# A change to a kernel

A Trainium2 kernel in raw Bass for eight cores. Each change is traced through the code before it is run; then its result is given, and at the end why.

## The inputs

From the reference program:

~~~python
kernel_name = 'mk_xattn_ffn_d2_seqx_r8_8f30dc'
~~~

The reference program's inputs, by name, type and shape, before any split over the cores:

~~~text
x: float32 [8, 128, 512]
ctx_4096: float32 [8, 128, 512]
mask_Bx1x4096_ff1: float32 [8, 1, 512]
mask_1x1xSxS2_ff0: float32 [1, 1, 128, 128]
L0_xattn_Wq: float32 [64, 128]
L0_xattn_bq: float32 [64]
L0_xattn_Wk: float32 [64, 128]
L0_xattn_bk: float32 [64]
L0_xattn_Wv: float32 [64, 128]
L0_xattn_bv: float32 [64]
L0_xattn_Wo: float32 [128, 64]
L0_xattn_bo: float32 [128]
L0_ffn_w_gate: float32 [1376, 512]
L0_ffn_w_up: float32 [1376, 512]
L0_ffn_w_down: float32 [512, 1376]
L1_xattn_Wq: float32 [4096, 512]
L1_xattn_Wk: float32 [1024, 512]
L1_xattn_Wv: float32 [1024, 512]
L1_xattn_Wo: float32 [512, 4096]
L1_xattn_q_norm_w: float32 [128]
L1_xattn_k_norm_w: float32 [128]
L1_ffn_w12: float32 [1024, 512]
L1_ffn_b12: float32 [1024]
L1_ffn_w3: float32 [512, 512]
L1_ffn_b3: float32 [512]
~~~

## The kernel

This version passes the check below. Parts that the changes do not touch are left out, as marked.

~~~python
from contextlib import ExitStack
import concourse.bass as bass
from concourse import mybir
F32 = mybir.dt.float32
FR = mybir.dt.float32r
ACT = mybir.ActivationFunctionType
ALU = mybir.AluOpType
AX_X = mybir.AxisListType.X
CORES = 8
P = 128
D = 512
KC = D // P
EPS = 1e-5
H0, DH0 = 8, 8
E0 = H0 * DH0
STACK = 32
NPATCH = D // P
MASKED = -1e30
# ... lines 19 to 22 left out
STREAM = (["k0", "k1", "v0", "g0", "u0", "g1", "u1", "d0", "g2", "u2", "d1", "d2", "v1", "q0", "q1"]
          + [n for g in range(2, KVH) for n in ([f"q{g}"] + [f"o{g - 3}"] * (g > 2))]
          + [f"o{g}" for g in range(KVH - 3, KVH)] + ["G", "U", "D"])
AT = {name: i for i, name in enumerate(STREAM)}
WHOLE = ("k0", "k1", "v0", "v1")
WIDTH = {"g2": LASTW, "u2": LASTW}
PARTS = {"d2": -(-LASTW // P)}
STAGES = 13
def used(name):
    return AT[name] + 1
def turned_parts(n):
    return n + 1 + (n >= NBLK - 1)
DOWN = ["d0", "d1", "d2"]
GATE = ["g0", "g1", "g2"]
UP = ["u0", "u1", "u2"]
# ... lines 38 to 43 stand in the diff
def build(nc, A, out):
    with ExitStack() as ctx:
        def alloc(stack):
            return lambda name, shape, dt=F32: stack.enter_context(nc.sbuf_tensor(name, shape, dt))
        ps = ctx.enter_context(nc.psum_tensor("ps", [P, 8, 512], F32))
        g_ = alloc(ctx)
        stage = g_("stage", [P, STAGES, KC, D])
        x = g_("x", [P, D])
        xn = g_("xn", [P, D])
        hT = g_("hT", [P, KC, P])
# ... lines 54 to 60 stand in the diff
        k_raw = g_("k_raw", [P, KVH, HD])
        k_norm = g_("k_norm", [P, KVH, HD])
        kT = g_("kT", [P, KVH, P])
        v = g_("v", [P, KVH, HD])
        ksum = g_("ksum", [P, KVH])
        kvar = g_("kvar", [P, KVH])
        krstd = g_("krstd", [P, KVH])
        norm_w = g_("norm_w", [P, 3])
        ones = g_("ones", [1, P])
        ones_r = g_("ones_r", [1, P], FR)
# ... lines 71 to 106 stand in the diff
            bias_in = a_("bias_in", [1, 3 * D])
            bias_hi = a_("bias_hi", [1, 3 * D], FR)
            bias_lo = a_("bias_lo", [1, 3 * D], FR)
            silu = a_("silu", [P, 2, D])
            gated = a_("gated", [P, 2, D])
            gT = a_("gT", [P, 2, KC, P])
# ... lines 113 to 116 left out
            qvar = a_("qvar", [P, GROUP])
            rq = a_("rq", [P, GROUP])
            prob = a_("prob", [P, 2, GROUP, P])
            negmax = a_("negmax", [P, 2, GROUP])
            den = a_("den", [P, 2, GROUP])
# ... lines 122 to 135 stand in the diff
            s_done masked_ready negmax_ready exp_ready rden_ready pn_ready p_turned pT_ready
            pv_done oT_ready
# ... lines 138 to 152 stand in the diff
            return AT[name] % STAGES
        def chunk_in(eng, name):
            eng.wait_ge(w_in[slot_of(name)], 16 * (AT[name] // STAGES + 1))
        block = ctx.enter_context(nc.Block())
# ... lines 157 to 165 stand in the diff
                if c >= STAGES:
                    sp.wait_ge(S["chunk_used"], c - STAGES + 1)
# ... lines 168 to 207 stand in the diff
            pool.wait_ge(S["kvar_ready"], 1)
            V.tensor_tensor(krstd[:], kvar[:], neghalf[:], ALU.pow).then_inc(S["krstd_ready"], 1)
            pool.wait_ge(S["krstd_ready"], 1)
            V.tensor_tensor(k_norm[:], k_raw[:], krstd[:].unsqueeze(2).broadcast_to([P, KVH, HD]), ALU.mult)\
             .then_inc(S["knorm_ready"], 1)
            ln_power(2)
            for s in range(STEPS):
# ... lines 215 to 217 left out
                if 1 <= s <= KVH:
                    g = s - 1
                    pool.wait_ge(S["rden_ready"], g + 1)
                    V.tensor_tensor(prob[:, g % 2], prob[:, g % 2],
                                    rden[:, g % 2].unsqueeze(2).broadcast_to([P, GROUP, P]), ALU.mult)\
                     .then_inc(S["pn_ready"], 1)
                if s in BIAS_STEPS:
                    i = BIAS_STEPS.index(s)
                    cols = slice(i * D, (i + 1) * D)
                    pool.wait_ge(S["bias_hi_ready"], i + 1)
                    V.tensor_tensor(bias_lo[:, cols], bias_in[:, cols], bias_hi[:, cols].bitcast(F32), ALU.subtract)\
                     .then_inc(S["bias_lo_ready"], 1)
            ln_power(3)
        @block.scalar
# ... lines 232 to 277 stand in the diff
                copy(hT[:], heads(LN_BANK)).then_inc(S["hT_ready"], 1)
            def gate(n, bank, w=D):
                act.wait_ge(S["chunk_used"], used(GATE[n]))
                wait(act, S["gated_ready"], n - 1)
                nc.scalar.activation(silu[:, n % 2, :w], ps[:, bank, :w], ACT.Silu).then_inc(S["silu_ready"], 1)
            def gated_evac(n, parts=KC, rows=P):
# ... lines 284 to 286 left out
                m = parts if rows == P else parts - 1
                last = copy(gT[:, n % 2, 0:m], heads(GT_BANK)[:, 0:m])
                if rows < P:
                    last.then_inc(S["gT_ready"], 1)
                    last = copy(gT[:rows, n % 2, m], heads(GT_BANK)[:rows, m])
                last.then_inc(S["gT_ready"], 1)
# ... lines 293 to 300 left out
            for n in range(2):
                act.wait_ge(S["kT_done"], n + 1)
                nc.scalar.activation(kT[:, 4 * n:4 * n + 4], heads(KT_BANKS[n]), ACT.Copy, scale=norm_w[:, 2:3])\
# ... lines 304 to 306 left out
            for s in range(STEPS):
                if 1 <= s <= KVH:
                    g = s - 1
                    act.wait_ge(S["q_turned"], g + 1)
                    wait(act, S["s_done"], g - 1)
                    copy(qT[:, g % 2], heads(QT_BANK)).then_inc(S["qT_ready"], 1)
                if s < KVH:
                    act.wait_ge(S["chunk_used"], used(f"q{s}"))
                    wait(act, S["qsum_ready"], s)
                    nc.scalar.activation(q_sq[:], heads(s % 2), ACT.Square).then_inc(S["sq_ready"], 1)
                if s in BIAS_STEPS:
                    i = BIAS_STEPS.index(s)
                    cols = slice(i * D, (i + 1) * D)
                    act.wait_ge(S["att_in"], 32)
                    copy(bias_hi[:, cols], bias_in[:, cols]).then_inc(S["bias_hi_ready"], 1)
                    if s == BIAS_STEPS[-1]:
                        copy(ones_r[:], ones[:]).then_inc(S["bias_hi_ready"], 1)
                if 1 <= s <= KVH:
                    act.wait_ge(S["negmax_ready"], g + 1)
                    for h in range(GROUP):
                        e = nc.scalar.activation(prob[:, g % 2, h], prob[:, g % 2, h], ACT.Exp,
                                                 bias=negmax[:, g % 2, h:h + 1], accum_out=den[:, g % 2, h:h + 1])
                    e.then_inc(S["exp_ready"], 1)
                if 2 <= s <= KVH + 1:
# ... lines 331 to 334 left out
                    copy(oT[:, g % 2], heads(OT_BANK)).then_inc(S["oT_ready"], 1)
            ln_evac(3)
            for j in range(2):
                act.wait_ge(*((S["half_done"], 1) if j == 0 else (S["chunk_used"], used("G"))))
                nc.scalar.activation(silu[:, j, :HALF], ps[:, j, :HALF], ACT.Silu).then_inc(S["silu_ready"], 1)
                act.wait_ge(S["g_turned"], NBLK + j + 1)
                copy(gT[:, 0, 2 * j:2 * j + 2], heads(G1T_BANKS[j])[:, 0:2]).then_inc(S["gT_ready"], 1)
# ... lines 342 to 421 stand in the diff
                wait(dve, S["g_turned"], n - 1)
                V.tensor_tensor(gated[:, n % 2, :w], ps[:, bank, :w], silu[:, n % 2, :w], ALU.mult)\
                 .then_inc(S["gated_ready"], 1)
# ... lines 425 to 431 stand in the diff
            dve.wait_ge(S["ksum_ready"], 1)
            V.tensor_scalar(kvar[:], ksum[:], 1.0 / HD, EPS, ALU.mult, ALU.add).then_inc(S["kvar_ready"], 1)
            gate_up(1, 3)
            gate_up(2, 1, LASTW)
            add_to_x(DOWN_BANK, "d2")
            layer_norm(2)
            dve.wait_ge(S["att_in"], 32)
            for s in range(STEPS):
                if 2 <= s <= KVH + 1:
                    g = s - 2
                    dve.wait_ge(S["p_turned"], g + 1)
                    wait(dve, S["pv_done"], g - 1)
                    V.tensor_copy(pT[:, g % 2], heads(PT_BANK)).then_inc(S["pT_ready"], 1)
                if s < KVH:
                    dve.wait_ge(S["sq_ready"], s + 1)
                    V.tensor_reduce(qsum[:], q_sq[:], AX_X, ALU.add).then_inc(S["qsum_ready"], 1)
                    dve.wait_ge(S["qsum_ready"], s + 1)
                    wait(dve, S["rq_ready"], s)
                    V.tensor_scalar(qvar[:], qsum[:], 1.0 / HD, EPS, ALU.mult, ALU.add).then_inc(S["qvar_ready"], 1)
                if 1 <= s <= KVH:
                    g = s - 1
                    dve.wait_ge(S["s_done"], g + 1)
                    wait(dve, S["p_turned"], g - 1)
                    V.tensor_tensor(prob[:, g % 2], heads(S_BANK), mask1[:].unsqueeze(1).broadcast_to([P, GROUP, P]),
                                    ALU.add).then_inc(S["masked_ready"], 1)
                    dve.wait_ge(S["masked_ready"], g + 1)
                    V.tensor_reduce(negmax[:, g % 2], prob[:, g % 2], AX_X, ALU.max, negate=True)\
                     .then_inc(S["negmax_ready"], 1)
                if s < KVH:
                    dve.wait_ge(S["rq_ready"], s + 1)
                    wait(dve, S["q_turned"], s - 1)
                    V.tensor_tensor(q_norm[:, s % 2], heads(s % 2), rq[:].unsqueeze(2).broadcast_to([P, GROUP, HD]),
                                    ALU.mult).then_inc(S["qnorm_ready"], 1)
                if 1 <= s <= KVH:
                    dve.wait_ge(S["exp_ready"], g + 1)
                    V.reciprocal(rden[:, g % 2], den[:, g % 2]).then_inc(S["rden_ready"], 1)
            add_to_x(WO_BANK, f"o{KVH - 1}")
            layer_norm(3)
            for j in range(2):
                dve.wait_ge(S["silu_ready"], NBLK + j + 1)
                dve.wait_ge(*((S["half_done"], 2) if j == 0 else (S["chunk_used"], used("U"))))
                V.tensor_tensor(gated[:, j, :HALF], ps[:, 2 + j, :HALF], silu[:, j, :HALF], ALU.mult)\
                 .then_inc(S["gated_ready"], 1)
            add_to_x(DOWN_BANK, "D")
# ... lines 476 to 485 stand in the diff
                cols = cols or slice(0, w)
                last = T.matmul(o, src, stage[:rows, slot_of(name), p, cols], start=start, stop=stop)
                if p == PARTS.get(name, KC) - 1 and cols.stop == w:
                    last.then_inc(S["chunk_used"], 1)
                return last
            def kv(name, p):
                i = WHOLE.index(name)
                if p == 0:
# ... lines 494 to 503 stand in the diff
                for k in range(n):
# ... lines 505 to 595 stand in the diff
            def project(name, bank, parts=range(KC), start=True):
                w = WIDTH.get(name, D)
                for k in parts:
                    part(name, k, ps[:, bank, :w], hT[:, k], start and k == 0, k == KC - 1)
            def turn_gated(n, w=D):
# ... lines 601 to 603 left out
                for k in range(-(-w // P)):
                    cols = min(P, w - k * P)
                    last = T.transpose(heads(GT_BANK)[:cols, k], gated[:, n % 2, k * P:k * P + cols], ident[:])
                last.then_inc(S["g_turned"], 1)
            def down(n, start, stop, w=D):
                pe.wait_ge(S["gT_ready"], turned_parts(n))
                parts = -(-w // P)
                for k in range(parts):
                    rows = min(P, w - k * P)
                    part(DOWN[n], k, ps[:, DOWN_BANK], gT[:rows, n % 2, k],
                         start and k == 0, stop and k == parts - 1)
            ln_turn(1)
            kv("v0", 3)
# ... lines 617 to 620 left out
            pe.wait_ge(S["v_copied"], 1)
# ... lines 622 to 630 left out
            for n in range(2):
                turn(KT_BANKS[n], lambda h: k_norm[:, 4 * n + h]).then_inc(S["kT_done"], 1)
            down(2, False, True, LASTW)
            for p in range(3):
                kv("v1", p)
            pe.wait_ge(S["kT_copied"], 2)
            ln_turn(2)
            kv("v1", 3)
            ln_wait(2)
            for s in range(STEPS):
                def output(parts):
                    for h in parts:
                        part(f"o{s - 3}", h, ps[:, WO_BANK], oT[:, (s - 3) % 2, h],
                             s == 3 and h == 0, s == STEPS - 1 and h == GROUP - 1)
                if s < KVH:
                    project(f"q{s}", s % 2, range(KC if s == 1 else 2))
                if 1 <= s <= KVH:
                    g = s - 1
                    pe.wait_ge(S["qnorm_ready"], g + 1)
                    wait(pe, S["qT_ready"], g)
                    turn(QT_BANK, lambda h: q_norm[:, g % 2, h]).then_inc(S["q_turned"], 1)
                if s < KVH and s != 1:
                    project(f"q{s}", s % 2, range(2, KC))
                if 2 <= s <= KVH + 1:
                    g = s - 2
                    pe.wait_ge(S["pn_ready"], g + 1)
                    wait(pe, S["pT_ready"], g)
                    turn(PT_BANK, lambda h: prob[:, g % 2, h]).then_inc(S["p_turned"], 1)
                if s == STEPS - 1:
                    pe.wait_ge(S["bias_hi_ready"], 4)
                    pe.wait_ge(S["bias_lo_ready"], 3)
                    for bank, cols in ((0, slice(0, HALF)), (1, slice(HALF, D)), (2, slice(D, D + HALF)),
                                       (3, slice(D + HALF, 2 * D)), (DOWN_BANK, slice(2 * D, 3 * D))):
                        o = ps[:, bank, :cols.stop - cols.start]
                        T.matmul(o, ones_r[:], bias_hi[:, cols], start=True, stop=False)
                        T.matmul(o, ones_r[:], bias_lo[:, cols], start=False, stop=False)
# ... lines 667 to 670 left out
                if 1 <= s <= KVH:
                    g = s - 1
                    pe.wait_ge(S["qT_ready"], g + 1)
                    wait(pe, S["masked_ready"], g)
                    for h in range(GROUP):
                        last = T.matmul(heads(S_BANK)[:, h], qT[:, g % 2, h], kT[:, g], start=True, stop=True)
                    last.then_inc(S["s_done"], 1)
                if 3 <= s <= KVH:
                    output(range(2))
                if 2 <= s <= KVH + 1:
                    g = s - 2
                    if g == 0:
                        pe.wait_ge(S["v_copied"], 2)
                    pe.wait_ge(S["pT_ready"], g + 1)
                    wait(pe, S["oT_ready"], g)
                    T.matmul(ps[:, OT_BANK], v[:, g], pT[:, g % 2].rearrange("p h n -> p (h n)"), start=True, stop=True)\
# ... lines 687 to 691 left out
            def half_project(name, bank, j):
                for k in range(KC):
                    last = part(name, k, ps[:, bank, :HALF], hT[:, k], False, k == KC - 1,
                                slice(j * HALF, (j + 1) * HALF))
                if j == 0:
                    last.then_inc(S["half_done"], 1)
            def half_turn(j):
                pe.wait_ge(S["gated_ready"], NBLK + j + 1)
                for k in range(2):
                    last = T.transpose(heads(G1T_BANKS[j])[:, k], gated[:, j, k * P:(k + 1) * P], ident[:])
                last.then_inc(S["g_turned"], 1)
            def half_down(j):
                pe.wait_ge(S["gT_ready"], turned_parts(NBLK - 1) + j + 1)
                for k in range(2 * j, 2 * j + 2):
                    part("D", k, ps[:, DOWN_BANK], gT[:, 0, k], False, k == KC - 1)
# ... lines 707 to 714 left out
def kernel(**inputs):
# ... lines 716 to 719 left out
    def stack(w, group, parts):
        o = np.zeros((P,) + w.shape[1:], w.dtype)
        for h in range(4):
            for r in range(parts):
                at = STACK * h + DH0 * r
                o[at:at + DH0] = w[(4 * group + h) * DH0:(4 * group + h + 1) * DH0]
        return o
    wst = np.zeros((P, 4, P), np.float32)
    stack_col = np.zeros((P, 6), np.float32)
    mask_sel = np.zeros((1, P), np.float32)
    for grp in range(2):
        wst[:, 2 * grp] = stack(a["L0_xattn_Wk"], grp, 3).T
        wst[:, 2 * grp + 1] = stack(a["L0_xattn_Wq"], grp, 3).T
        stack_col[:, 2 * grp] = stack(a["L0_xattn_bk"], grp, 3)
        stack_col[:, 2 * grp + 1] = stack(a["L0_xattn_bq"], grp, 3)
        stack_col[3 * DH0::STACK, 2 * grp + 1] = 1.0
    for h in range(4):
        stack_col[STACK * h + DH0:STACK * h + 2 * DH0, 4] = -1.0
        stack_col[STACK * h + 2 * DH0:STACK * h + 3 * DH0, 5] = -1.0
    mask_sel[0, 3 * DH0::STACK] = 1.0
    wo0 = np.zeros((P, 2, P), np.float32)
# ... lines 741 to 776 left out
    for b in range(CORES):
        ctx = a["ctx_4096"][b]
# ... lines 779 to 786 left out
    A = {n[3:]: nc.dram_tensor(n, v.shape, mybir.dt.from_np(v.dtype), kind="ExternalInput").ap()
# ... lines 788 to 792 left out
~~~

## The check

Each version is built for the chip and then run in the instruction-level simulator with its race detector on. The run must end, and the outputs must be finite and agree with the reference within bounds. A version can fail by a data race, a semaphore race, a deadlock, NaN or inf, wrong values, a read of memory that it has not written, or a refusal by the build. The simulator fills memory that was never written with NaN and refuses most reads of bytes that still belong to an earlier tile. The race detector takes semaphore waits and drains, with what follows from them, as order. Queue order serves between TensorE's matmuls and transposes, except in the row-tile case below; on another engine it does not order a compute instruction's write after an earlier compute instruction's read, whatever the distance. It also counts as data races, when nothing orders them, two engines on one PSUM bank and 32-partition quadrant, reads included; two matmuls from different row tiles of one tiling mode into one bank and quadrant; and two Pool instructions in which different Q7 cores both read or both write the same 16 partitions, the cores being counted from each operand's start partition. A wait on an engine's compute instruction covers its earlier compute instructions. Most reads of SBUF or PSUM bytes last written under another tensor's name are refused, padding included.

## Change 1, to the kernel above

~~~diff
--- before.py
+++ after.py
@@ -38,6 +38,7 @@
 HALF = D // 2
 BIAS_STEPS = (3, 4, 5)
 STEPS = KVH + 3
+FILL = 12
 def wait(eng, sem, value):
     if value > 0:
         eng.wait_ge(sem, value)
@@ -54,7 +55,7 @@
         ctxT = g_("ctxT", [P, KC, P])
         ident = g_("ident", [P, P])
         neghalf = g_("neghalf", [P, KVH])
-        stats = g_("stats", [P, 6])
+        stats = g_("stats", [P, 2, 6])
         meanvar = g_("meanvar", [P, 2])
         vareps = g_("vareps", [P, 1])
         rstd = g_("rstd", [P, 1])
@@ -71,36 +72,30 @@
         with ExitStack() as l0:
             a_ = alloc(l0)
             ctx_nat = a_("ctx_nat", [P, D])
-            wst_in = a_("wst_in", [P, 4, P])
-            wst_hi = a_("wst_hi", [P, 4, P], FR)
-            wst_lo = a_("wst_lo", [P, 4, P], FR)
-            stack_col = a_("stack_col", [P, 10])
+            wst = a_("wst", [P, 4, P])
+            stack_col = a_("stack_col", [P, 6])
+            q_sel = a_("q_sel", [P, 1])
+            q_bias = a_("q_bias", [P, 2])
             wv0 = a_("wv0", [P, E0])
             bv0 = a_("bv0", [P, E0])
-            mask_sel_in = a_("mask_sel_in", [1, P])
-            mask_sel = a_("mask_sel", [1, P], FR)
+            sel_rows = a_("sel_rows", [2, P + 1])
             mask_row = a_("mask_row", [1, D])
             mask_step = a_("mask_step", [1, D])
-            mask_bias = a_("mask_bias", [1, D], FR)
-            xn0_hi = a_("xn0_hi", [P, D], FR)
-            xn0_lo = a_("xn0_lo", [P, D], FR)
-            q_stack = a_("q_stack", [P, 2, D], FR)
-            k_stack = a_("k_stack", [P, 2, D], FR)
+            key_rows = a_("key_rows", [2, D])
+            q_stack = a_("q_stack", [P, 2, D])
+            k_stack = a_("k_stack", [P, 2, D])
             v_aug = a_("v_aug", [P, NPATCH, H0, DH0 + 1])
-            smax0 = a_("smax0", [P, 4, 8])
-            work0 = a_("work0", [P, 2, 4, 4, P])
-            pT0 = a_("pT0", [P, 4, 4, P])
-            neg_hi = pT0[:].rearrange("p h s n -> p h (s n)").bitcast(FR)
+            neg_pad = a_("neg_pad", [P, 2, 4, P])
+            pT0 = a_("pT0", [P, 4, 2, 4, P])
             rden0 = a_("rden0", [P, NPATCH, H0])
             o_tile = a_("o_tile", [P, NPATCH, E0])
             gel = a_("gel", [P, 2, P])
-            gel_hi = a_("gel_hi", [P, 2, P], FR)
-            gel_lo = a_("gel_lo", [P, 2, P], FR)
-            wo0_in = a_("wo0_in", [P, 2, P])
-            wo0_hi = a_("wo0_hi", [P, 2, P], FR)
-            wo0_lo = a_("wo0_lo", [P, 2, P], FR)
+            gel_masked = a_("gel_masked", [P, 2, P])
+            wo0 = a_("wo0", [P, 2, P])
             bo0 = a_("bo0", [P, 1])
+            mask_g = a_("mask_g", [P, 2, P])
             mask_b = a_("mask_b", [P, D])
+            zeros = a_("zeros", [P, D], mybir.dt.bfloat16)
         with ExitStack() as l1:
             a_ = alloc(l1)
             mask1 = a_("mask1", [P, P])
@@ -122,14 +117,14 @@
             rden = a_("rden", [P, 2, GROUP])
             pT = a_("pT", [P, 2, GROUP, P])
             oT = a_("oT", [P, 2, GROUP, P])
-        names = """x_in early_in ctxT_in ctx_in mask_in late_in att_in out_written
-            ident_zero ident_ready const_ready
+        names = """x_in wst_in early_in ctxT_in ctx_in value_in late_in att_in out_written
+            ident_zero ident_ready const_ready zeros_ready
             chunk_used
             ln_step ln_rstd xn_ready ln_turned hT_ready
-            col_ready wst_hi_ready wst_lo_ready factor_ready maskb_ready xh_ready xl_ready
-            stack_done neghi_ready stack_ready v0_done v0_ready vaug_ready
-            s0_done max0_ready sub0_ready exp0_ready t0_done t0_ready t0_last_ready pv0_done rden0_ready o0_ready
-            oT0_done gelu_ready gelhi_ready gello_ready wo0_hi_ready wo0_lo_ready wo0_done delta0_ready x_ready
+            sel_zero key_zero wst_ready q_sel_ready q_bias_ready mask_step_ready mask_ready factor_ready
+            k_stack_done q_stack_done k_stack_ready q_stack_ready v0_done v0_ready vaug_ready neg_zero
+            s0_done max0_ready max_done max_ready st0_done exp0_ready pv0_done rden0_ready o0_ready
+            oT0_done gelu_ready gel_ready wo0_done bo_ready xb_ready half0_ready stats_ready x_ready
             k_copied v_copied ksq_ready ksum_ready kvar_ready krstd_ready knorm_ready kT_done kT_copied
             half_done silu_ready gated_ready g_turned gT_ready
             sq_ready qsum_ready qvar_ready rq_ready qnorm_ready q_turned qT_ready
@@ -138,15 +133,20 @@
             bias_hi_ready bias_lo_ready""".split()
         S = {n: ctx.enter_context(nc.semaphore(n)) for n in names}
         w_in = [ctx.enter_context(nc.semaphore(f"w_in{i}")) for i in range(STAGES)]
-        STACKS = ((1, 6), (0, 7), (2, 5), (3, 4))
-        T0_BANK = 4
-        KV_BANK, PV0_BANK, WO0_BANK, OT0_BANK = 6, 7, 4, 5
-        LN_BANK, GT_BANK, DOWN_BANK = 5, 6, 7
+        K0_BANK, Q0_BANK = 4, 6
+        ST_BANKS = 4, 0, 2, 4
+        V0_BANK, PV0_BANK, WO0_BANKS, OT0_BANKS = 3, 6, (1, 4), (2, 3)
+        KV_BANKS = 0, 5, 6, 6
+        LN_BANK, GT_BANK, DOWN_BANK = 4, 6, 7
         KT_BANKS = 4, 5
         G1T_BANKS = 6, 4
         QT_BANK, S_BANK, PT_BANK, OT_BANK, WO_BANK = 2, 3, 4, 5, 6
-        scores0 = ps[:, 0:4, :].rearrange("p a (s n) -> p a s n", s=4)
-        pv0 = ps[:, PV0_BANK, 0:4 * H0 * (DH0 + 1)].rearrange("p (a h e) -> p a h e", a=NPATCH, h=H0)
+        def pv0(q):
+            return ps[:, PV0_BANK + q, 0:2 * H0 * (DH0 + 1)].rearrange("p (a h e) -> p a h e", a=2, h=H0)
+        def pair_cols(q):
+            return slice(2 * P * q, 2 * P * (q + 1))
+        def tiles(bank):
+            return ps[:, bank:bank + 2, :].rearrange("p a (s n) -> p a s n", n=P)
         def heads(bank, n=GROUP):
             return ps[:, bank].rearrange("p (h d) -> p h d", h=n)
         def slot_of(name):
@@ -157,9 +157,12 @@
         @block.sync
         def _(sp):
             sp.dma_start(x[:], A["x"]).then_inc(S["x_in"], 16)
-            for dst, src in ((wst_in[:], A["wst"]), (stack_col[:, 0:6], A["stack_col"]),
-                             (mask_sel_in[:], A["mask_sel"]), (mask_row[:], A["mask"])):
-                sp.dma_start(dst, src).then_inc(S["early_in"], 16)
+            sp.dma_start(wst[:], A["wst"]).then_inc(S["wst_in"], 16)
+            sp.dma_start(stack_col[:], A["stack_col"]).then_inc(S["early_in"], 16)
+            sp.dma_start(mask_row[:], A["mask"]).then_inc(S["early_in"], 16)
+            sp.wait_ge(S["sel_zero"], 1)
+            sp.dma_start(sel_rows[0:1, 0:P], A["mask_sel"]).then_inc(S["early_in"], 16)
+            sp.dma_start(sel_rows[1:2, 1:P + 1], A["mask_sel"]).then_inc(S["early_in"], 16)
             sp.dma_start(ctxT[:], A["ctxT"]).then_inc(S["ctxT_in"], 16)
             def chunk_load(c):
                 name = STREAM[c]
@@ -168,40 +171,49 @@
                 n, w = PARTS.get(name, KC), WIDTH.get(name, D)
                 sp.dma_start(stage[:, slot_of(name), 0:n, :w], A["weights"][c, :, 0:n, :w])\
                   .then_inc(w_in[slot_of(name)], 16)
-            chunk_load(0)
-            sp.dma_start(ctx_nat[:], A["ctx"]).then_inc(S["ctx_in"], 16)
-            for dst, src in ((wv0[:], A["wv0"]), (bv0[:], A["bv0"].partition_broadcast(P)), (wo0_in[:], A["wo0"]),
-                             (bo0[:], A["bo0"]), (norm_w[:, 0:2], A["norm_w"]),
-                             (mask_b[:], A["mask"].rearrange("a s -> (a s)").partition_broadcast(P))):
-                sp.dma_start(dst, src).then_inc(S["late_in"], 16)
-            for c in range(1, STAGES):
+            for c in range(STAGES):
                 chunk_load(c)
             for c in range(STAGES, len(STREAM)):
                 if STREAM[c] == "q0":
-                    sp.wait_ge(S["x_ready"], 1)
+                    sp.wait_ge(S["half0_ready"], 2)
                     sp.dma_start(mask1[:], A["mask1"]).then_inc(S["att_in"], 16)
                     sp.dma_start(bias_in[:], A["bias"]).then_inc(S["att_in"], 16)
                 chunk_load(c)
-            sp.wait_ge(S["x_ready"], 4)
+            sp.wait_ge(S["x_ready"], 3)
             sp.dma_start(out, x[:]).then_inc(S["out_written"], 16)
             sp.wait_ge(S["out_written"], 16)
         @block.gpsimd
         def _(pool):
             V = nc.gpsimd
             V.memset(neghalf[:], -0.5).then_inc(S["const_ready"], 1)
+            V.memset(sel_rows[:], 0.0).then_inc(S["sel_zero"], 1)
+            V.memset(zeros[:], 0.0).then_inc(S["zeros_ready"], 1)
             V.memset(ident[:], 0.0).then_inc(S["ident_zero"], 1)
             V.memset(ones[:], 1.0).then_inc(S["const_ready"], 1)
             V.memset(v_aug[:], 1.0).then_inc(S["vaug_ready"], 1)
             pool.wait_ge(S["ident_zero"], 1)
             V.affine_select(out=ident[:], in_=ident[:], compare_op=ALU.not_equal, fill=1.0, base=0,
                             pattern=[[-1, P]], channel_multiplier=1).then_inc(S["ident_ready"], 1)
+            V.memset(key_rows[:], 1.0).then_inc(S["key_zero"], 1)
             def ln_power(i):
-                pool.wait_ge(S["ln_step"], 3 * i + 3)
+                pool.wait_ge(S["ln_step"], 2 * i + 2)
                 V.tensor_tensor(rstd[:], vareps[:], neghalf[:, 0:1], ALU.pow).then_inc(S["ln_rstd"], 1)
             pool.wait_ge(S["const_ready"], 2)
+            pool.wait_ge(S["wst_in"], 16)
+            V.memset(wst[:].rearrange("p m (h c) -> p m h c", c=STACK)[:, 1::2, :, DH0:3 * DH0], 0.0)\
+             .then_inc(S["wst_ready"], 1)
             ln_power(0)
-            pool.wait_ge(S["wo0_hi_ready"], 1)
-            V.tensor_tensor(wo0_lo[:], wo0_in[:], wo0_hi[:].bitcast(F32), ALU.subtract).then_inc(S["wo0_lo_ready"], 1)
+            pool.wait_ge(S["early_in"], 16 * 4)
+            pool.wait_ge(S["key_zero"], 1)
+            V.tensor_scalar(mask_step[:], mask_row[:], 0.0, -MASKED, ALU.is_gt, ALU.mult).then_inc(S["mask_step_ready"], 1)
+            pool.wait_ge(S["mask_step_ready"], 1)
+            V.tensor_scalar(key_rows[0:1, :], mask_step[:], MASKED, None, ALU.add).then_inc(S["mask_ready"], 1)
+            V.memset(neg_pad[:], 0.0).then_inc(S["neg_zero"], 1)
+            pool.wait_ge(S["late_in"], 16 * 6)
+            V.tensor_scalar(mask_b[:], mask_b[:], bo0[:], None, ALU.mult).then_inc(S["bo_ready"], 1)
+            pool.wait_ge(S["bo_ready"], 1)
+            pool.wait_ge(S["xn_ready"], 2)
+            V.tensor_tensor(x[:], x[:], mask_b[:], ALU.add).then_inc(S["xb_ready"], 1)
             ln_power(1)
             pool.wait_ge(S["k_copied"], 2)
             V.tensor_tensor(k_norm[:], k_raw[:], k_raw[:], ALU.mult).then_inc(S["ksq_ready"], 1)
@@ -232,46 +244,45 @@
         def _(act):
             def copy(o, i):
                 return nc.scalar.activation(o, i, ACT.Copy)
-            act.wait_ge(S["early_in"], 16 * 4)
-            copy(wst_hi[:], wst_in[:]).then_inc(S["wst_hi_ready"], 1)
-            copy(mask_sel[:], mask_sel_in[:]).then_inc(S["wst_hi_ready"], 1)
-            act.wait_ge(S["xn_ready"], 1)
-            copy(xn0_hi[:], xn[:]).then_inc(S["xh_ready"], 1)
-            act.wait_ge(S["col_ready"], 1)
-            for i, (m, bank) in enumerate(STACKS):
-                act.wait_ge(S["stack_done"], i + 1)
-                nc.scalar.activation(neg_hi[:, m], ps[:, bank], ACT.Identity, bias=stack_col[:, 6 + m:7 + m],
-                                     scale=stack_col[:, 4 + m % 2:5 + m % 2]).then_inc(S["neghi_ready"], 1)
+            act.dma_start(ctx_nat[:], A["ctx"]).then_inc(S["ctx_in"], 16)
+            act.dma_start(wv0[:], A["wv0"]).then_inc(S["ctx_in"], 16)
+            act.dma_start(bv0[:], A["bv0"].partition_broadcast(P)).then_inc(S["value_in"], 16)
+            mask_pairs = A["mask"].rearrange("o (q a n) -> o a q n", q=2, a=2)
+            for dst, src in ((mask_b[:], A["mask"].rearrange("a s -> (a s)").partition_broadcast(P)),
+                             (bo0[:], A["bo0"]), (wo0[:], A["wo0"]), (norm_w[:, 0:2], A["norm_w"]),
+                             (mask_g[0:E0], mask_pairs[0, 0].partition_broadcast(E0)),
+                             (mask_g[E0:P], mask_pairs[0, 1].partition_broadcast(E0))):
+                act.dma_start(dst, src).then_inc(S["late_in"], 16)
+            def q_evac(q):
+                for g in range(2):
+                    nc.scalar.activation(q_stack[:, g, pair_cols(q)], ps[:, Q0_BANK + q, g * 2 * P:(g + 1) * 2 * P], ACT.Identity,
+                                         bias=q_bias[:, g:g + 1]).then_inc(S["q_stack_ready"], 1)
             def kv_copy(i):
                 act.wait_ge(S["chunk_used"], used(WHOLE[i]))
                 dst = (k_raw, v)[i // 2][:, 4 * (i % 2):4 * (i % 2) + 4]
-                copy(dst, heads(KV_BANK)).then_inc(S[("k_copied", "v_copied")[i // 2]], 1)
+                copy(dst, heads(KV_BANKS[i])).then_inc(S[("k_copied", "v_copied")[i // 2]], 1)
             def exp0(u):
-                q, half = divmod(u, 2)
-                act.wait_ge(S["sub0_ready"], u + 1)
-                w = work0[:, q, 2 * half:2 * half + 2]
-                nc.scalar.activation(w, w, ACT.Exp, scale=float(DH0) ** -0.5).then_inc(S["exp0_ready"], 1)
-            def evac_t0(u):
-                q, half = divmod(u, 2)
-                for j in range(2):
-                    act.wait_ge(S["t0_done"], 2 * u + j + 1)
-                    wait(act, S["pv0_done"], 4 * (q - 1) + 2 * half + j + 1)
-                    copy(pT0[:, 2 * half + j], heads(T0_BANK + j)).then_inc(S["t0_ready"], 1)
-            act.wait_ge(S["late_in"], 16 * 6)
-            copy(wo0_hi[:], wo0_in[:]).then_inc(S["wo0_hi_ready"], 1)
+                act.wait_ge(S["st0_done"], u + 1)
+                nc.scalar.activation(pT0[:, u], tiles(ST_BANKS[u]), ACT.Exp, scale=float(DH0) ** -0.5)\
+                  .then_inc(S["exp0_ready"], 1)
+            def gelu0(q):
+                act.wait_ge(S["oT0_done"], q + 1)
+                nc.scalar.activation(gel[:, q], ps[:, OT0_BANKS[q], 0:P], ACT.Gelu).then_inc(S["gelu_ready"], 1)
+            act.wait_ge(S["q_bias_ready"], 1)
+            for q in range(2):
+                act.wait_ge(S["q_stack_done"], q + 1)
+                q_evac(q)
+            act.wait_ge(S["max_done"], 1)
+            q_evac(0)
             exp0(0)
-            evac_t0(0)
+            act.wait_ge(S["max_done"], 2)
+            q_evac(1)
             exp0(1)
             exp0(2)
-            evac_t0(1)
+            exp0(3)
+            gelu0(0)
             kv_copy(0)
-            exp0(3)
-            evac_t0(2)
-            act.wait_ge(S["oT0_done"], 1)
-            nc.scalar.activation(gel[:], ps[:, OT0_BANK, 0:2 * P].rearrange("p (s n) -> p s n", s=2), ACT.Gelu)\
-              .then_inc(S["gelu_ready"], 1)
-            act.wait_ge(S["gelu_ready"], 1)
-            copy(gel_hi[:], gel[:]).then_inc(S["gelhi_ready"], 1)
+            gelu0(1)
             kv_copy(1)
             def ln_evac(i):
                 act.wait_ge(S["ln_turned"], i)
@@ -342,80 +353,82 @@
         @block.vector
         def _(dve):
             V = nc.vector
-            def layer_norm(i, between=lambda: None):
-                wait(dve, S["x_ready"], i)
-                V.bn_stats(stats[:], x[:]).then_inc(S["ln_step"], 1)
-                dve.wait_ge(S["ln_step"], 3 * i + 1)
+            def stats_of(i, half):
+                n = D // 2
+                V.bn_stats(stats[:, half], x[:, half * n:(half + 1) * n]).then_inc(S["stats_ready"], 1)
+            def normalize(i, halves=1):
+                dve.wait_ge(S["stats_ready"], 2 * i + 2)
                 V.bn_aggr(meanvar[:], stats[:]).then_inc(S["ln_step"], 1)
-                dve.wait_ge(S["ln_step"], 3 * i + 2)
+                dve.wait_ge(S["ln_step"], 2 * i + 1)
                 V.tensor_scalar(vareps[:], meanvar[:, 1:2], EPS, None, ALU.add).then_inc(S["ln_step"], 1)
-                between()
                 dve.wait_ge(S["ln_rstd"], i + 1)
-                V.tensor_scalar(xn[:], x[:], meanvar[:, 0:1], rstd[:], ALU.subtract, ALU.mult).then_inc(S["xn_ready"], 1)
+                for q in range(2):
+                    V.tensor_scalar(xn[:, pair_cols(q)], x[:, pair_cols(q)], meanvar[:, 0:1], rstd[:],
+                                    ALU.subtract, ALU.mult).then_inc(S["xn_ready"], 1)
+            def layer_norm(i):
+                dve.wait_ge(S["x_ready"], i - 1)
+                for half in range(2):
+                    stats_of(i, half)
+                normalize(i)
             dve.wait_ge(S["x_in"], 16)
-            def early():
-                dve.wait_ge(S["early_in"], 16 * 4)
-                V.tensor_tensor(stack_col[:, 6:10].rearrange("p (a b) -> p a b", b=2),
-                                stack_col[:, 0:4].rearrange("p (a b) -> p a b", b=2),
-                                stack_col[:, 4:6].unsqueeze(1).broadcast_to([P, 2, 2]), ALU.mult)\
-                 .then_inc(S["col_ready"], 1)
-                dve.wait_ge(S["wst_hi_ready"], 1)
-                V.tensor_tensor(wst_lo[:], wst_in[:], wst_hi[:].bitcast(F32), ALU.subtract)\
-                 .then_inc(S["wst_lo_ready"], 1)
-            layer_norm(0, early)
-            V.tensor_scalar(mask_step[:], mask_row[:], 0.0, -MASKED, ALU.is_gt, ALU.mult).then_inc(S["maskb_ready"], 1)
-            dve.wait_ge(S["xh_ready"], 1)
-            V.tensor_tensor(xn0_lo[:], xn[:], xn0_hi[:].bitcast(F32), ALU.subtract).then_inc(S["xl_ready"], 1)
-            dve.wait_ge(S["maskb_ready"], 1)
-            V.tensor_scalar(mask_bias[:], mask_step[:], MASKED, None, ALU.add).then_inc(S["maskb_ready"], 1)
-            for i, (m, bank) in enumerate(STACKS):
-                dve.wait_ge(S["neghi_ready"], i + 1)
-                V.scalar_tensor_tensor((k_stack, q_stack)[m % 2][:, m // 2], ps[:, bank], stack_col[:, m:m + 1],
-                                       pT0[:, m].rearrange("p s n -> p (s n)"), ALU.add, ALU.add).then_inc(S["stack_ready"], 1)
-            def soft0(u):
+            for half in range(2):
+                stats_of(0, half)
+            normalize(0)
+            dve.wait_ge(S["early_in"], 16 * 4)
+            V.scalar_tensor_tensor(q_sel[:], stack_col[:, 4:5], 1.0, stack_col[:, 5:6], ALU.add, ALU.add)\
+             .then_inc(S["q_sel_ready"], 1)
+            dve.wait_ge(S["q_sel_ready"], 1)
+            V.tensor_scalar(q_bias[:], stack_col[:, 1:4:2], q_sel[:], None, ALU.mult).then_inc(S["q_bias_ready"], 1)
+            def k_evac(q):
+                dve.wait_ge(S["k_stack_done"], q + 1)
+                V.tensor_tensor(k_stack[:, :, pair_cols(q)], ps[:, K0_BANK + q].rearrange("p (g n) -> p g n", g=2),
+                                stack_col[:, 0:4:2].unsqueeze(2).broadcast_to([P, 2, 2 * P]), ALU.add)\
+                 .then_inc(S["k_stack_ready"], 1)
+            def max0(u):
                 q, half = divmod(u, 2)
-                s = ps[:, 2 * half:2 * half + 2].rearrange("p a (s n) -> p (a s) n", n=P)
                 dve.wait_ge(S["s0_done"], u + 1)
-                V.tensor_reduce(smax0[:, u], s, AX_X, ALU.max).then_inc(S["max0_ready"], 1)
-                dve.wait_ge(S["max0_ready"], u + 1)
-                V.tensor_tensor(work0[:, q, 2 * half:2 * half + 2].rearrange("p a s n -> p (a s) n"), s,
-                                smax0[:, u].unsqueeze(2).broadcast_to([P, 8, P]), ALU.subtract)\
-                 .then_inc(S["sub0_ready"], 1)
-            def evac_t0(u):
-                q, half = divmod(u, 2)
-                for j in range(2):
-                    dve.wait_ge(S["t0_done"], 2 * u + j + 1)
-                    wait(dve, S["pv0_done"], 4 * (q - 1) + 2 * half + j + 1)
-                    V.tensor_copy(pT0[:, 2 * half + j], heads(T0_BANK + j)).then_inc(S["t0_last_ready"], 1)
-            def out0():
-                dve.wait_ge(S["pv0_done"], 8)
-                V.reciprocal(rden0[:].unsqueeze(3), pv0[:, :, :, DH0:DH0 + 1]).then_inc(S["rden0_ready"], 1)
-                dve.wait_ge(S["rden0_ready"], 1)
-                V.tensor_tensor(o_tile[:].rearrange("p s (h e) -> p s h e", e=DH0), pv0[:, :, :, 0:DH0],
-                                rden0[:].unsqueeze(3).broadcast_to([P, NPATCH, H0, DH0]), ALU.mult)\
+                V.tensor_reduce(neg_pad[:, q].rearrange("p s (h c) -> p h s c", c=STACK)
+                                [:, 2 * half:2 * half + 2, :, 3 * DH0 + 1],
+                                tiles(2 * half), AX_X, ALU.max, negate=True).then_inc(S["max0_ready"], 1)
+            def out0(q):
+                dve.wait_ge(S["pv0_done"], q + 1)
+                both = slice(2 * q, 2 * q + 2)
+                V.reciprocal(rden0[:, both].unsqueeze(3), pv0(q)[:, :, :, DH0:DH0 + 1]).then_inc(S["rden0_ready"], 1)
+                dve.wait_ge(S["rden0_ready"], q + 1)
+                V.tensor_tensor(o_tile[:, both].rearrange("p s (h e) -> p s h e", e=DH0), pv0(q)[:, :, :, 0:DH0],
+                                rden0[:, both].unsqueeze(3).broadcast_to([P, 2, H0, DH0]), ALU.mult)\
                  .then_inc(S["o0_ready"], 1)
-            soft0(0)
-            dve.wait_ge(S["late_in"], 16 * 6)
+            def mask_gel(q):
+                dve.wait_ge(S["gelu_ready"], q + 1)
+                V.tensor_tensor(gel_masked[:, q], gel[:, q], mask_g[:, q], ALU.mult).then_inc(S["gel_ready"], 1)
+            def add0(q):
+                dve.wait_ge(S["wo0_done"], q + 1)
+                V.tensor_tensor(x[:, pair_cols(q)], ps[:, WO0_BANKS[q], 0:2 * P], x[:, pair_cols(q)], ALU.add)\
+                 .then_inc(S["half0_ready"], 1)
+                dve.wait_ge(S["half0_ready"], q + 1)
+                stats_of(1, q)
             dve.wait_ge(S["vaug_ready"], 1)
+            dve.wait_ge(S["value_in"], 16)
             dve.wait_ge(S["v0_done"], 1)
             V.tensor_tensor(v_aug[:, :, :, 0:DH0],
-                            ps[:, 5, 0:NPATCH * E0].rearrange("p (s h e) -> p s h e", s=NPATCH, h=H0),
+                            ps[:, V0_BANK, 0:NPATCH * E0].rearrange("p (s h e) -> p s h e", s=NPATCH, h=H0),
                             bv0[:].rearrange("p (h e) -> p h e", e=DH0).unsqueeze(1).broadcast_to([P, NPATCH, H0, DH0]),
                             ALU.add).then_inc(S["v0_ready"], 1)
-            soft0(1)
-            soft0(2)
-            soft0(3)
-            evac_t0(3)
-            out0()
+            k_evac(0)
+            k_evac(1)
+            dve.wait_ge(S["neg_zero"], 1)
+            for u in range(4):
+                max0(u)
+            dve.wait_ge(S["late_in"], 16 * 6)
             V.tensor_scalar(norm_w[:, 2:3], norm_w[:, 0:1], norm_w[:, 1:2], float(HD) ** -0.5,
                             ALU.mult, ALU.mult).then_inc(S["factor_ready"], 1)
-            dve.wait_ge(S["gelhi_ready"], 1)
-            V.tensor_tensor(gel_lo[:], gel[:], gel_hi[:].bitcast(F32), ALU.subtract).then_inc(S["gello_ready"], 1)
-            dve.wait_ge(S["wo0_done"], 1)
-            V.scalar_tensor_tensor(mask_b[:], ps[:, WO0_BANK], bo0[:], mask_b[:], ALU.add, ALU.mult)\
-             .then_inc(S["delta0_ready"], 1)
-            dve.wait_ge(S["delta0_ready"], 1)
-            V.tensor_tensor(x[:], x[:], mask_b[:], ALU.add).then_inc(S["x_ready"], 1)
+            dve.wait_ge(S["xb_ready"], 1)
+            out0(0)
+            mask_gel(0)
+            out0(1)
+            add0(0)
+            mask_gel(1)
+            add0(1)
             def gate_up(n, bank, w=D):
                 dve.wait_ge(S["silu_ready"], n + 1)
                 dve.wait_ge(S["chunk_used"], used(UP[n]))
@@ -425,7 +438,7 @@
             def add_to_x(bank, last):
                 dve.wait_ge(S["chunk_used"], used(last))
                 V.tensor_tensor(x[:], x[:], ps[:, bank], ALU.add).then_inc(S["x_ready"], 1)
-            layer_norm(1)
+            normalize(1)
             gate_up(0, 1)
             dve.wait_ge(S["ksq_ready"], 1)
             V.tensor_reduce(ksum[:], k_norm[:], AX_X, ALU.add).then_inc(S["ksum_ready"], 1)
@@ -476,10 +489,6 @@
         @block.tensor
         def _(pe):
             T = nc.tensor
-            def three(o, s_hi, s_lo, m_hi, m_lo, start, stop):
-                T.matmul(o, s_hi, m_hi, start=start, stop=False)
-                T.matmul(o, s_hi, m_lo, start=False, stop=False)
-                return T.matmul(o, s_lo, m_hi, start=False, stop=stop)
             def part(name, p, o, src, start, stop, cols=None):
                 chunk_in(pe, name)
                 w, rows = WIDTH.get(name, D), src.shape[0]
@@ -494,10 +503,12 @@
                     chunk_in(pe, name)
                     if i == 0:
                         pe.wait_ge(S["ctxT_in"], 16)
-                        pe.wait_ge(S["stack_ready"], 1)
+                        pe.wait_ge(S["exp0_ready"], 2)
+                    elif i == 1:
+                        pe.wait_ge(S["exp0_ready"], 4)
                     else:
-                        pe.wait_ge(S[("k_copied", "v_copied")[(i - 1) // 2]], (i - 1) % 2 + 1)
-                last = T.matmul(ps[:, KV_BANK], ctxT[:, p], stage[:, slot_of(name), p], start=p == 0, stop=p == KC - 1)
+                        pe.wait_ge(S[("k_copied", "v_copied")[i - 2]], 1)
+                last = T.matmul(ps[:, KV_BANKS[i]], ctxT[:, p], stage[:, slot_of(name), p], start=p == 0, stop=p == KC - 1)
                 if p == KC - 1:
                     last.then_inc(S["chunk_used"], 1)
             def turn(bank, src, n=KC, w=P):
@@ -505,91 +516,120 @@
                     last = T.transpose(heads(bank)[:, k], src(k), ident[:])
                 return last
             pe.wait_ge(S["ident_ready"], 1)
-            pe.wait_ge(S["wst_hi_ready"], 2)
-            pe.wait_ge(S["wst_lo_ready"], 1)
-            pe.wait_ge(S["xh_ready"], 1)
-            pe.wait_ge(S["xl_ready"], 1)
-            for i, (m, bank) in enumerate(STACKS):
-                last = three(ps[:, bank], wst_hi[:, m], wst_lo[:, m], xn0_hi[:], xn0_lo[:], True, m % 2 == 1)
-                if m % 2 == 0:
-                    pe.wait_ge(S["maskb_ready"], 2)
-                    last = T.matmul(ps[:, bank], mask_sel[:], mask_bias[:], start=False, stop=True)
-                last.then_inc(S["stack_done"], 1)
-            def values():
-                pe.wait_ge(S["ctx_in"], 16)
-                pe.wait_ge(S["late_in"], 16 * 6)
-                pe.wait_ge(S["stack_ready"], 3)
-                for s in range(NPATCH):
-                    last = T.matmul(ps[:, 5, s * E0:(s + 1) * E0], ctx_nat[:, s * P:(s + 1) * P], wv0[:],
-                                    start=True, stop=True)
-                last.then_inc(S["v0_done"], 1)
+            pe.wait_ge(S["zeros_ready"], 1)
+            for _ in range(FILL):
+                T.matmul(ps[:, 0], zeros[:, 0:P], zeros[:], start=True, stop=True)
+            pe.wait_ge(S["ctx_in"], 32)
+            for s in range(NPATCH):
+                last = T.matmul(ps[:, V0_BANK, s * E0:(s + 1) * E0], ctx_nat[:, s * P:(s + 1) * P], wv0[:],
+                                start=True, stop=True)
+            last.then_inc(S["v0_done"], 1)
+            def group(g):
+                return slice(g * 2 * P, (g + 1) * 2 * P)
+            def stacks(q):
+                if q == 0:
+                    pe.wait_ge(S["wst_ready"], 1)
+                pe.wait_ge(S["xn_ready"], q + 1)
+                cols = pair_cols(q)
+                for g in range(2):
+                    T.matmul(ps[:, K0_BANK + q, group(g)], wst[:, 2 * g], xn[:, cols], start=g == 0, stop=False)
+                for g in range(2):
+                    last = T.matmul(ps[:, Q0_BANK + q, group(g)], wst[:, 2 * g + 1], xn[:, cols], start=g == 0, stop=g == 1)
+                last.then_inc(S["q_stack_done"], 1)
+                pe.wait_ge(S["mask_ready"], 1)
+                for g in range(2):
+                    last = T.matmul(ps[:, K0_BANK + q, group(g)], sel_rows[:, 0:P], key_rows[:, cols], start=False, stop=g == 1)
+                last.then_inc(S["k_stack_done"], 1)
+            def score_tiles(bank, u, turned):
+                q, half = divmod(u, 2)
+                for s in range(4):
+                    grp, patch = s // 2, 2 * q + s % 2
+                    for a in range(2):
+                        h = 2 * half + a
+                        rows = slice(STACK * h, STACK * h + STACK)
+                        cols = slice(patch * P, patch * P + P)
+                        qs, ks = q_stack[rows, grp, cols], k_stack[rows, grp, cols]
+                        last = T.matmul(tiles(bank)[:, a, s], ks if turned else qs, qs if turned else ks,
+                                        start=True, stop=True)
+                return last
             def scores(u):
                 q, half = divmod(u, 2)
-                wait(pe, S["sub0_ready"], u - 1)
+                pe.wait_ge(S["k_stack_ready"], q + 1)
+                pe.wait_ge(S["q_stack_ready"], 2 * q + 2)
+                if u == 1:
+                    pe.wait_ge(S["v0_ready"], 1)
+                if u >= 2:
+                    pe.wait_ge(S["max0_ready"], u - 1)
+                score_tiles(2 * half, u, False).then_inc(S["s0_done"], 1)
+            def add_max(q):
+                pe.wait_ge(S["max0_ready"], 2 * q + 2)
                 for s in range(4):
-                    grp, patch = s // 2, 2 * q + s % 2
-                    for h in range(2 * half, 2 * half + 2):
-                        rows = slice(STACK * h, STACK * h + STACK)
-                        cols = slice(patch * P, patch * P + P)
-                        last = T.matmul(scores0[:, h, s], q_stack[rows, grp, cols], k_stack[rows, grp, cols],
-                                        start=True, stop=True)
-                last.then_inc(S["s0_done"], 1)
-            def turn_p0(u):
+                    last = T.matmul(ps[:, Q0_BANK + q, s * P:(s + 1) * P], neg_pad[:, q, s], ident[:],
+                                    start=False, stop=s == 3, skip_group_check=True)
+                last.then_inc(S["max_done"], 1)
+            def scores_turned(u):
+                q, half = divmod(u, 2)
+                pe.wait_ge(S["q_stack_ready"], 4 + 2 * q + 2)
+                if u == 0:
+                    pe.wait_ge(S["k_stack_ready"], 2)
+                elif u < 3:
+                    pe.wait_ge(S["max0_ready"], u + 2)
+                else:
+                    pe.wait_ge(S["exp0_ready"], 1)
+                score_tiles(ST_BANKS[u], u, True).then_inc(S["st0_done"], 1)
+            def times_v0(u):
                 q, half = divmod(u, 2)
                 pe.wait_ge(S["exp0_ready"], u + 1)
-                if u == 0:
-                    pe.wait_ge(S["stack_ready"], 4)
-                    pe.wait_ge(S["v0_ready"], 1)
-                for j in range(2):
-                    wait(pe, S["t0_ready"], 2 * u - 1 + j)
-                    turn(T0_BANK + j, lambda s: work0[:, q, 2 * half + j, s]).then_inc(S["t0_done"], 1)
-            def times_v0(u):
-                q, half = divmod(u, 2)
-                for j in range(2):
-                    pe.wait_ge(*((S["t0_last_ready"], j + 1) if u == 3 else (S["t0_ready"], 2 * u + j + 1)))
-                    h = 2 * half + j
+                for a in range(2):
                     for s in range(4):
-                        last = T.matmul(pv0[:, 2 * q + s % 2, 4 * (s // 2) + h], pT0[:, h, s],
-                                        v_aug[:, 2 * q + s % 2, 4 * (s // 2) + h], start=True, stop=True)
+                        patch, head = 2 * q + s % 2, 4 * (s // 2) + 2 * half + a
+                        last = T.matmul(pv0(q)[:, s % 2, head], pT0[:, u, a, s], v_aug[:, patch, head],
+                                        start=True, stop=True)
+                if half == 1:
                     last.then_inc(S["pv0_done"], 1)
-            kv("k0", 0)
-            pe.wait_ge(S["stack_ready"], 4)
+            def turn_o0(q):
+                pe.wait_ge(S["o0_ready"], q + 1)
+                T.transpose(ps[:, OT0_BANKS[q], 0:P], o_tile[:, 2 * q:2 * q + 2].rearrange("p a e -> p (a e)"), ident[:])\
+                 .then_inc(S["oT0_done"], 1)
+            def out_patches(q):
+                pe.wait_ge(S["gel_ready"], q + 1)
+                for a in range(2):
+                    last = T.matmul(ps[:, WO0_BANKS[q], a * P:(a + 1) * P], wo0[:, a], gel_masked[:, q],
+                                    start=True, stop=True)
+                last.then_inc(S["wo0_done"], 1)
+            stacks(0)
+            stacks(1)
             scores(0)
             scores(1)
-            values()
+            scores(2)
+            add_max(0)
+            scores(3)
+            scores_turned(0)
+            scores_turned(1)
+            add_max(1)
+            times_v0(0)
+            scores_turned(2)
+            times_v0(1)
+            scores_turned(3)
+            kv("k0", 0)
+            times_v0(2)
+            turn_o0(0)
             kv("k0", 1)
-            scores(2)
-            turn_p0(0)
+            times_v0(3)
+            pe.wait_ge(S["late_in"], 16 * 6)
             kv("k0", 2)
-            times_v0(0)
-            scores(3)
-            turn_p0(1)
+            out_patches(0)
             kv("k0", 3)
-            times_v0(1)
-            turn_p0(2)
+            turn_o0(1)
             kv("k1", 0)
-            turn_p0(3)
-            times_v0(2)
-            times_v0(3)
             kv("k1", 1)
-            pe.wait_ge(S["t0_last_ready"], 2)
-            pe.wait_ge(S["o0_ready"], 1)
-            for q in range(2):
-                last = T.transpose(ps[:, OT0_BANK, q * P:(q + 1) * P],
-                                   o_tile[:, 2 * q:2 * q + 2].rearrange("p a e -> p (a e)"), ident[:])
-            last.then_inc(S["oT0_done"], 1)
+            out_patches(1)
             kv("k1", 2)
             kv("k1", 3)
-            pe.wait_ge(S["gello_ready"], 1)
-            pe.wait_ge(S["wo0_lo_ready"], 1)
-            out_patches = ps[:, WO0_BANK].rearrange("p (s a n) -> p a s n", s=2, a=2)
-            for a in range(2):
-                last = three(out_patches[:, a], wo0_hi[:, a], wo0_lo[:, a], gel_hi[:], gel_lo[:], True, True)
-            last.then_inc(S["wo0_done"], 1)
             for p in range(3):
                 kv("v0", p)
             def ln_turn(i):
-                pe.wait_ge(S["xn_ready"], i + 1)
+                pe.wait_ge(S["xn_ready"], 2 * i + 2)
                 turn(LN_BANK, lambda k: xn[:, k * P:(k + 1) * P]).then_inc(S["ln_turned"], 1)
             def ln_wait(i):
                 pe.wait_ge(S["hT_ready"], i)
~~~

### Trace

1. Hunks in order.
- `FILL = 12`; `stats` becomes [P,2,6].
- The l0 buffers lose the hi/lo splits and gain `sel_rows` [2,129], `key_rows` [2,512], `neg_pad`, a pT0 indexed by u, `mask_g` and bf16 `zeros`.
- Semaphore names and PSUM bank constants change; `pv0(q)`, `pair_cols` and `tiles` are new.
- Sync: new loads, `sel_rows` after `sel_zero`, final wait `x_ready` 3.
- Pool: memsets, zeroing part of `wst`, mask rows, `mask_b` times `bo0`, x update.
- ScalarE: issues DMAs, evacuates q stacks, exps and gelus.
- VectorE: halved statistics, `k_evac`, `max0`, `out0`, `add0`.
- TensorE: fill matmuls, fp32 stacks, scores, max added into the Q0 banks, turned scores, values, output.

2. Does `sel_rows` get its bytes in order? Pool memsets all 2x129 (`sel_zero` 1). SP waits for 1, then writes row 0 columns 0..127 and row 1 columns 1..128. The matmul reads `sel_rows[:, 0:P]`: row 0 is mask_sel, row 1 is mask_sel shifted by one, with column 0 zero from the memset. mask_sel is 1 at 24, 56, 88, 120, so row 1 hits 25, 57, 89, 121. `early_in` reaches 64 (stack_col, mask, two sel), and Pool waits for all 64 before `mask_ready`; TensorE waits on `mask_ready`. Closed transitively.

3. `key_rows`: memset to 1.0, `key_zero`; Pool waits for it and for `early_in` 64, then writes row 0 as `mask_step + MASKED` after `mask_step_ready`. Row 1 stays 1. K rows 24 of each strip thus hold the mask, and rows 25 hold 1. K weights at these rows are zero (`stack` fills only 3*8 rows).

4. `wst` zeroing: `[:, 1::2, :, DH0:3*DH0]` clears Q rows 8..23 of each strip. K keeps three copies. The Q bias is `stack_col[:,1:4:2] * q_sel`; q_sel = col4 + 1.0 + col5, which is 0 on rows 8..23 and 1 elsewhere. So q rows 0..7 are q, row 24 is 1, row 25 is bias 0 until the max. Dot product: q·k + mask. The result stays right without a threefold product. `scalar_tensor_tensor` with scalar 1.0 is (col4+1)+col5, consistent.

5. Bank starts in `stacks(q)`: K0 banks 4, 5; Q0 banks 6, 7; g=0 `start=True` clears the whole bank, g=1 uses start False into clear columns and overwrites. Then the mask matmul accumulates, K=2 rows. Row groups: 128-row matmuls followed by a 2-row matmul, partitions 0..1, in the same bank. Are those different row tiles of one tiling mode? The 2-row tile spans row group 0, the others the full array, so the modes differ; queue order serves. The old code did a one-row mask_sel matmul into the same bank likewise.

6. Scores: `tiles(bank)[:, a, s]`, with h = 2*half+a selecting rows 32h, the row tile. For u=0, a=0 goes to bank 0 from row tile 0, a=1 to bank 1 from tile 32. For u=1 banks 2, 3 take tiles 64, 96. One row tile per bank. u=2 uses banks 0, 1 with tiles 0, 32 after `max0_ready` 1. Turned: ST_BANKS 4,0,2,4 for u 0..3: banks 4/5 tiles 0/32; banks 0/1 tiles 64/96 (u=1, half=1); banks 2/3 tiles 0/32 (u=2); banks 4/5 tiles 64/96 (u=3). Does u=1 in bank 0 with tile 64 follow scores(2) in bank 0 with tile 0? It waits `max0_ready >= 3`, which follows `s0_done` 3: ordered. u=2 in bank 2 follows scores(3) tile 64; waits `max0_ready` 4. u=3 in bank 4 after u=0: waits `exp0_ready` 1, and exp0(0) waited `st0_done` 1. Closed. FILL matmuls in bank 0 are full rows against scores(0) tile 0: a different mode, and scores(0) waits on evacuations of later matmuls besides.

7. Bank handover. V0 bank 3: read by VectorE for `v0_ready`; scores(1) waits `v0_ready` 1. VectorE order: v0 evacuation, k_evac, max0. Bank 4/5: scores_turned(0) waits `k_stack_ready` 2. Closed.

8. `add_max(q)` writes Q0_BANK+q with start False. Does it collide with ScalarE's read? It waits `max0_ready` 2q+2, which implies scores, hence `q_stack_ready` 2q+2. The has_written bits are set across the bank, so it adds. Output columns s*128: s = 2*grp + patch%2, matching `group(g)` = grp*256 plus patch offset. `neg_pad[:, q, s]` is [queries, 128], so transposing by ident puts -max at partition 32h+25: `neg_pad` column c=25 of strip h. `max0` writes `[:, 2half:2half+2, :, 25]` as h,s; the input is a,s,n; shapes [P,2,4] agree. `q_evac(q)` then waits `max_done` q+1, rewriting q_stack.

9. Does q_evac(0)'s rewrite race with score reads? `max_done` 1 comes after scores(2) in TensorE order; scores(0), scores(1) are earlier, covered. scores(2) reads columns 256.. (patches 2, 3), scores(3) likewise. q_evac(1) waits `max_done` 2, after scores(3). `scores_turned(u)` waits `q_stack_ready` 4+2q+2: q=0 needs 6, q=1 needs 8. Good. Would scores(2)'s wait on `q_stack_ready` 4 be met correctly? The first pass gives 4. All increments come from ScalarE in order.

10. Deadlock check. TensorE: scores(3) waits `max0_ready` 2; add_max(0) before it also waits 2; scores_turned(0) waits `q_stack_ready` 6 after max_done 1; scores_turned(1) waits `max0_ready` 3; add_max(1) waits 4; times_v0(0) waits exp0 1; ScalarE does q_evac(0), exp0(0), then `max_done` 2: issued by then. times_v0(0) writes pv0 bank 6. Q0_BANK 6 was read by q_evac(0) before exp0(0): ordered. Bank 7: times_v0(2) waits exp0 3, after q_evac(1). turned(2) needs 8: q_evac(1) precedes exp0(1). kv("k0",0) waits exp0 2, bank 0, released by exp0(1). kv k1 bank 5 waits exp0 4.

11. out0(0) needs `pv0_done` 1 and `xb_ready`. Pool's `xb_ready` needs late_in 96 and `xn_ready` 2; VectorE reached that earlier. Pool's x write follows the VectorE normalize reads (xn 2) and bn_stats before them. ScalarE `gelu0(0)` waits oT0 bank 2, kv_copy(0), gelu0(1). OT0 bank 2 was used by turned(2), banks 2/3; turn_o0(0) sits after times_v0(2), which waited exp0 3: read done. Bank 3 likewise. WO0 bank 1: last held turned(1), exp0 2 done; bank 4: turned(3), exp0 4 done by times_v0(3).

12. VectorE order: out0(0), mask_gel(0), out0(1), add0(0), mask_gel(1), add0(1). mask_gel(0) needs gelu 1, after exp0(3): turned(3) precedes turn_o0. out0(1) needs times_v0(3), before out_patches(0). turn_o0(1) follows `o0_ready` 2; gelu0(1) comes after kv_copy(0), whose kv k0 part 3 precedes turn_o0(1). No cycle.
`pv0` banks 6 and 7 differ per q, so TensorE in bank 7 and VectorE in bank 6 do not meet. For v0: KV_BANKS 6 needs `v_copied`/`k_copied`: i=2 waits `k_copied` 1; bank 6 read by out0(0), `o0_ready` 1 waited.

13. gelu masking: `mask_g` rows 0..63 are patch a=0 of q, 64..127 a=1; `gel` partition a*64+e. wo0 is [P,2,P] zero-padded per a. `mask_g` loads DMA pairs q by n: shape [64,2,128]. Output: mask*(Wo·gel) + mask*bo, provided the mask scales linearly; the same algebra as the old `(ps+bo)*mask`.

14. Layer norm counts: `xn_ready` two each; `ln_turn(i)` waits 2i+2. `layer_norm(2)` waits `x_ready` 1, from add_to_x d2: first x_ready. Layer 3 waits 2; output 3. `stats` counts 2i+2 fit. normalize(1) reads x after `stats_ready` 4, which followed half0. xn rewrite at i=1 against TensorE stack reads: VectorE had waited `k_stack_done` 2, after all xn reads. bn_stats halves of 256 with bn_aggr on [P,2,6] match. LN_BANK 4 after add0(1) read bank 4: xn 4 follows. gate_up bank 1 after add0(0): hT comes later.

15. l1 overlays l0. SP's mask1 and bias_in loads wait `half0_ready` 2; ScalarE's silu/gT writes follow LN 1. Does anything of l0 still get read? `zeros`, `wst`, `mask_g`, `gel_masked` all end before wo0_done 2. Pool's and ScalarE's l0 accesses chain into it as well.

16. Space: wst 2048, q/k 8192, pT0 16384, neg_pad 4096 and the rest shrink against the removed work0 16384 and pT0 8192. Fp32 moving 256 columns, operands FP32 with FP32, bf16 zeros with bf16: legal. Matmul with N=9 into 36-byte steps stays within the bank: 2*8*9=144 words.

17. Forecast: the riskiest access is the second accumulation into banks 6 and 7, closed by `max0_ready` 2q+2 and the `max_done` waits. Residual doubt lies in rounding: the max term goes through fp32 with mask -1e30, where masked keys fall to 0 after exp. A fully masked row would give a max of about -1e30, its negation at row 25 cancelling exactly. No fault stands; a pass is forecast.

Verdict before the run: it passes the check (chance of passing: 77 in 100).

### Result

The version passed the check. It also gave the right result on a Trainium2 chip.

## Why change 1 passed

A near version failed with a data race:

~~~text
PsumBankConflict: PSUM bank conflict (core 0): Activation READ(ps) and the earlier PE WRITE(ps) both use PSUM bank 6, partitions 0-31, and nothing orders them: the earlier instruction is PE instruction #25 and engine Activation is only synchronized with PE instructions through #20.
Prior Instruction I-667 :  PE Matmult out=[dt.float32@ps_set+3328:[[4096, 128], [1, 256]]] in=[dt.float32@xn_set+256:[[512, 128], [1, 256]], dt.float32@wst_set+128:[[512, 128], [1, 128]]] start_tensor_calc=True stop_tensor_calc=True tile_size=(128, 128) tile_position=(0, 0) 
[cut]
~~~

From that version to this one (the hunks that bear on the fault; 8 others are left out):

~~~diff
--- before.py
+++ after.py
@@ -255,5 +256,5 @@
             def q_evac(q):
                 for g in range(2):
-                    nc.scalar.activation(q_stack[:, g, pair_cols(q)], ps[:, Q0_BANK + g, pair_cols(q)], ACT.Identity,
+                    nc.scalar.activation(q_stack[:, g, pair_cols(q)], ps[:, Q0_BANK + q, g * 2 * P:(g + 1) * 2 * P], ACT.Identity,
                                          bias=q_bias[:, g:g + 1]).then_inc(S["q_stack_ready"], 1)
             def kv_copy(i):
@@ -381,5 +382,5 @@
             def k_evac(q):
                 dve.wait_ge(S["k_stack_done"], q + 1)
-                V.tensor_tensor(k_stack[:, :, pair_cols(q)], ps[:, K0_BANK:K0_BANK + 2, pair_cols(q)],
+                V.tensor_tensor(k_stack[:, :, pair_cols(q)], ps[:, K0_BANK + q].rearrange("p (g n) -> p g n", g=2),
                                 stack_col[:, 0:4:2].unsqueeze(2).broadcast_to([P, 2, 2 * P]), ALU.add)\
                  .then_inc(S["k_stack_ready"], 1)
@@ -530,11 +533,11 @@
                 cols = pair_cols(q)
                 for g in range(2):
-                    T.matmul(ps[:, K0_BANK + g, cols], wst[:, 2 * g], xn[:, cols], start=True, stop=False)
+                    T.matmul(ps[:, K0_BANK + q, group(g)], wst[:, 2 * g], xn[:, cols], start=g == 0, stop=False)
                 for g in range(2):
-                    last = T.matmul(ps[:, Q0_BANK + g, cols], wst[:, 2 * g + 1], xn[:, cols], start=True, stop=True)
+                    last = T.matmul(ps[:, Q0_BANK + q, group(g)], wst[:, 2 * g + 1], xn[:, cols], start=g == 0, stop=g == 1)
                 last.then_inc(S["q_stack_done"], 1)
                 pe.wait_ge(S["mask_ready"], 1)
                 for g in range(2):
-                    last = T.matmul(ps[:, K0_BANK + g, cols], sel_rows[:, 0:P], key_rows[:, cols], start=False, stop=True)
+                    last = T.matmul(ps[:, K0_BANK + q, group(g)], sel_rows[:, 0:P], key_rows[:, cols], start=False, stop=g == 1)
                 last.then_inc(S["k_stack_done"], 1)
             def score_tiles(bank, u, turned):
~~~

The easiest break was the Q stack evacuation while TensorE still fills the other column half. `stacks(q)` runs for q=0 and then q=1, and ScalarE's `q_evac(0)` starts at `q_stack_done` 1. The passing version gives each half its own bank: `ps[:, Q0_BANK + q, group(g)]` is written and `ps[:, Q0_BANK + q, g * 2 * P:(g + 1) * 2 * P]` is read, so `q_evac(0)` reads bank 6 while `stacks(1)` writes bank 7.

The near version indexed by group instead: `ps[:, Q0_BANK + g, cols]`. There `stacks(1)` wrote columns 256 to 511 of bank 6 while `q_evac(0)` read columns 0 to 255 of that bank. The message names the write: `ps_set+3328` is 6*512+256, with `xn_set+256` as moving operand and `wst_set+128` as weights, so g=0 of `stacks(1)`. The Activation instruction is cut off, but the counts point to `q_evac(0)`. In the passing code 12 `FILL` matmuls, four for the values and four in `stacks(0)` up to `q_stack_done` 1 make 20, which is as far as the message says Activation was synchronized; two mask matmuls, two K matmuls and this one make #25. Disjoint columns do not help: the Trainium skill's PSUM page says two engines on one bank and quadrant collide whatever the address, and the check applies that rule.

The K stacks moved to `K0_BANK + q` in the same way. Sharing a bank between two groups now needs `start=g == 0`, which leaves the second group's columns clear to be overwritten.

The trace in hindsight. The forecast was right. Step 5 set out the new bank layout but never asked whether `q_evac(0)` meets `stacks(1)`; step 12 made the per-q bank argument only for `pv0`. Step 7 likewise checked only later handovers.

In step 4 "clears Q rows 8..23" concerns columns of `wst`, which become stack rows, and its values hold. The sizes in step 16 hold too: `neg_pad` in fp32 takes 2*4*128*4 = 4096 bytes per partition.

Step 13 leaned on host lines left out for the padding of `wo0`. The result settles the doubts about rounding and the mask on the inputs tried, on the chip too.

To carry over. When matmuls are split into column halves so that another engine can read the first half early, check that the halves lie in different PSUM banks, and that groups then open at once in one bank start only once.
